# A change to a kernel

A Trainium2 kernel in raw Bass. Each change is traced through the code before it is run; then its result is given, and at the end why.

## The inputs

From the reference program:

~~~python
kernel_name = 'mk_lm_tower_d1_tok_ids768_r4_5d402c'
~~~

The reference program's inputs, by name, type and shape:

~~~text
x: int32 [2, 1024]
mask_BS_f1_0: float32 [2, 1024]
L0_tok_W3: float32 [64, 5, 3]
L0_tok_W5: float32 [64, 5, 5]
L0_tok_W7: float32 [64, 5, 7]
L0_tok_ln_gamma: float32 [192]
L0_tok_ln_beta: float32 [192]
L0_attn_qkv_w: float32 [2304, 192]
L0_attn_qkv_b: float32 [2304]
L0_attn_proj_w: float32 [192, 768]
L0_attn_proj_b: float32 [192]
L0_ffn_gumbel_weights: float32 [3]
L0_ffn_n1l_g: float32 [192]
L0_ffn_n1l_b: float32 [192]
L0_ffn_n1s_g: float32 [192]
L0_ffn_n1s_b: float32 [192]
L0_ffn_w_qkv: float32 [192, 576]
L0_ffn_w_proj: float32 [192, 192]
L0_ffn_b_proj: float32 [192]
L0_ffn_n2l_g: float32 [192]
L0_ffn_n2l_b: float32 [192]
L0_ffn_n2s_g: float32 [192]
L0_ffn_n2s_b: float32 [192]
L0_ffn_w_fc1: float32 [192, 768]
L0_ffn_b_fc1: float32 [768]
L0_ffn_w_fc2: float32 [768, 192]
L0_ffn_b_fc2: float32 [192]
~~~

## The kernel

This version passes the check below. Parts that the changes do not touch are left out, as marked.

~~~python
from contextlib import ExitStack
import concourse.bass as bass
from concourse import mybir
F32 = mybir.dt.float32
F32R = mybir.dt.float32r
BF16 = mybir.dt.bfloat16
I32 = mybir.dt.int32
ALU = mybir.AluOpType
ACT = mybir.ActivationFunctionType
AX = mybir.AxisListType
P = 128
B = 2
S = 1024
N = B * S
C = 192
CH = C - P
TB = N // P
KB = S // P
HALF = S // 2
# ... lines 20 to 23 left out
MROW = 96
KC = MROW + 2
CONV_ROWS = 99
KEEP = [C, C // 2, C // 3]
HKEEP = [H, H // 2, H // 3]
F = 4 * C
FB = F // P
NROT = 3
NP = 4
def tower(nc, a, out):
    with ExitStack() as ctx:
        def sb(name, shape, dt=F32):
            return ctx.enter_context(nc.sbuf_tensor(name, shape, dt))
        def sem(name):
            return ctx.enter_context(nc.semaphore(name))
        PS = ctx.enter_context(nc.psum_tensor("PS", [P, 8, HALF], F32))
        scoreB = [PS[:, 2 * i:2 * i + 2, :] for i in range(2)]
        rotT = [PS[:, 4 + i, :] for i in range(NROT)]
        psO = PS[:, 7, :]
        HT = sb("HT", [P, TB, C])
        XAh = sb("XAh", [P, N], F32R)
        XAl = sb("XAl", [P, N], F32R)
        XC = sb("XC", [P, N], F32R)
        BIG = sb("BIG", [P, 12288])
        QK = sb("QK", [P, 8 * S], F32R)
        PA = sb("PA", [P, 6 * S])
        TQ = sb("TQ", [P, S])
        HH = sb("HH", [P, S], F32R)
        LL = sb("LL", [P, S], F32R)
# ... lines 53 to 58 left out
        MZ = sb("MZ", [P, 2, KB, P], BF16)
        MC = sb("MC", [P, 2, KB])
        DEN = sb("DEN", [P, HALF])
        REC = sb("REC", [P, HALF])
        ORAW = sb("ORAW", [P, HALF])
        identF = sb("identF", [P, P])
# ... lines 65 to 67 left out
        MV = sb("MV", [P, 5, TB, 2])
        SD = sb("SD", [P, 5, TB])
        RS = sb("RS", [P, 5, TB])
        NB = sb("NB", [P, 5, TB])
        gcols = sb("gcols", [P, 3, B, 2, 2])
# ... lines 73 to 76 left out
        maskc = sb("maskc", [P, TB])
        vocab = sb("vocab", [P, 1])
        gw = sb("gw", [P, 3])
        b1c = sb("b1c", [P, FB])
        rows = sb("rows", [P, 5, C])
        bias1 = sb("bias1", [P, C])
        bias2 = sb("bias2", [P, B, C])
        biasM = sb("biasM", [P, B, C])
        def q_of(u):
            return QK[:, (u % 2) * S:(u % 2 + 1) * S]
        def k_of(u):
            return QK[:, (2 + u % 2) * S:(3 + u % 2) * S]
        def q2_of(u):
            return QK[:, (4 + u % 2) * S:(5 + u % 2) * S]
        def k2_of(u):
            return QK[:, (6 + u % 2) * S:(7 + u % 2) * S]
        def q3_of(u):
            return QK[:, (u % 3) * S:(u % 3 + 1) * S]
        def k3_of(u):
            return QK[:, (3 + u % 3) * S:(4 + u % 3) * S]
        def prob(i):
            return PA[:, (i % NP) * S:(i % NP + 1) * S]
        def psum_of(u):
            return PA[:, (NP + u % 2) * S:(NP + 1 + u % 2) * S]
        OT = BIG[:, :].rearrange("p (b h x n) -> p b h x n", b=B, h=PAIRS, x=2)
        Y = BIG[:, 0:TB * C].rearrange("p (t c) -> p t c", t=TB)
        NT = [BIG[:, o:o + TB * 2 * P].rearrange("p (t c) -> p t c", t=TB) for o in (TB * C, TB * C, 7168)]
# ... lines 104 to 106 left out
        HB = BIG[:, 3072:3072 + 3 * FB * HALF].rearrange("p (e m n) -> p e m n", e=3, m=FB)
        V2S = V1[:, 0, :, :].rearrange("p a b -> p (a b)")[:, 0:3 * KB * V2W].rearrange("p (u t d) -> p u t d", u=3, t=KB)
        O2U = [x[0:MROW, :].bitcast(F32).rearrange("p (g n) -> p g n", g=2) for x in (XAh, XAl)]
        R2 = [x.rearrange("p (b n) -> p b n", b=B) for x in (XC[0:MROW, :].bitcast(F32), BIG[0:MROW, 7168:9216])]
        O2 = BIG[0:MROW, 3072:3072 + 4 * S].rearrange("p (g b n) -> p g b n", g=2, b=B)
# ... lines 112 to 114 left out
        W2R = BIG[:, 9408:9408 + 6 * C]
        W2h = QK[:, 6 * S:6 * S + 6 * C]
        W2l = [QK[:, 6 * S + 6 * C:6 * S + 9 * C], WL[:, :, :, :].rearrange("p a b c -> p (a b c)")[:, 0:3 * C]]
# ... lines 118 to 123 stand in the diff
        def xbank(stage, g, c):
            return PS[:, (4 if stage else 0) + 2 * (g % 2) + c, :]
        QD = nc.dram_tensor("QD", [B, H, 2 * D2, S], F32, kind="Internal").ap()
        KD = nc.dram_tensor("KD", [B, H, 2 * D2, S], F32, kind="Internal").ap()
# ... lines 128 to 133 stand in the diff
        pool_step = sem("pool_step")
        consts = sem("consts")
        conv_in = sem("conv_in")
        conv_out = sem("conv_out")
# ... lines 138 to 145 stand in the diff
        std_ready = sem("std_ready")
# ... lines 147 to 152 stand in the diff
        wl_done = sem("wl_done")
        w_used = sem("w_used")
        b_ready = sem("b_ready")
# ... lines 156 to 166 left out
        ll_done = sem("ll_done")
        moved_b = [sem(f"moved_b{i}") for i in range(2)]
        moved_c = [sem(f"moved_c{i}") for i in range(2)]
        proj_ready = sem("proj_ready")
        proj_used = sem("proj_used")
        w_loaded = sem("w_loaded")
        q2_ready = sem("q2_ready")
        q2_high = sem("q2_high")
        q2_low = sem("q2_low")
        q2_stored = [sem(f"q2_stored{i}") for i in range(2)]
        loaded3 = [sem(f"loaded{i}") for i in range(3)]
        v2s_ready = sem("v2s_ready")
        sums_in = sem("sums_in")
        sums_out = sem("sums_out")
        o2_copied = sem("o2_copied")
        o2_stored = [sem(f"o2_stored{i}") for i in range(2)]
        o2_in = sem("o2_in")
# ... lines 184 to 189 stand in the diff
        nphase = {}
        def barrier(eng, name):
            nphase[name] = nphase.get(name, 0) + 1
            eng.drain().then_inc(phase_done, 1)
            eng.wait_ge(phase_done, 5 * nphase[name])
        block = ctx.enter_context(nc.Block())
        LN = [(HT, HT, 1e-12), (HT, NT[0], 1e-5), (HT, Y, 1e-5), (Y, NT[1], 1e-5), (Y, NT[2], 1e-5)]
# ... lines 197 to 205 stand in the diff
        def unit_tiles(j, var):
            t = []
            for i in range(KB):
# ... lines 209 to 223 left out
        BODY = sum(len(unit_tiles(j, MID)) for j in range(4))
        BODY0 = sum(len(unit_tiles(j, FIRST)) for j in range(4))
# ... lines 226 to 238 left out
        PRO2, ROT2 = 2, 2 * KB + 2
        LOADS3 = 16 * 3
        AHEAD = 10
# ... lines 242 to 248 stand in the diff
                             (WP2[:, 0, :, :].rearrange("p b c -> p (b c)"), a["wp2"]),
                             (gw[:, :], a["gw"].partition_broadcast(P)),
                             (rows[:, :, :], a["rows"].partition_broadcast(P))]:
                sp.dma_start(dst, src).then_inc(loads, 16)
            sp.dma_start(WRAW[:, :, :, :].rearrange("p a b c -> p (a b c)"), a["w1"][0]).then_inc(raw1, 16)
            sp.dma_start(qkb[:, :], a["qkb"][0]).then_inc(raw1, 16)
            def move(k, nth):
                sp.wait_ge(ll_done, nth)
                mb, mc = moved_b[k % 2], moved_c[k % 2]
                for dst, src, sem_ in [(q_of(k)[0:D1], HH[0:D1], mb), (q_of(k)[D1:P], LL[0:D1], mb),
                                       (k_of(k)[0:D1], HH[D1:P], mb), (k_of(k)[D1:P], HH[D1:P], mb),
                                       (q2_of(k)[0:D1], HH[0:D1], mc), (k2_of(k)[0:D1], LL[D1:P], mc)]:
                    sp.dma_start(dst.bitcast(F32), src.bitcast(F32)).then_inc(sem_, 16)
# ... lines 262 to 275 left out
                    sp.wait_ge(rot_ready, keys_used)
                    move(j, nth)
            body1(0, FIRST)
# ... lines 279 to 285 stand in the diff
                    .then_inc(loaded3[k % 3], 16)
                for part in range(2):
                    sp.dma_start(k3_of(k)[2 * D2 * part:2 * D2 * part + 2 * D2].bitcast(F32),
                                 KD[b, h, D2 * part:D2 * part + D2].unsqueeze(0).broadcast_to([2, D2, S]))\
                        .then_inc(loaded3[k % 3], 16)
            for n, (m, b) in enumerate(M2):
                sp.wait_ge(q2_high, 2 * n + 2)
                sp.wait_ge(q2_low, 2 * n + 2)
                dst = (QD if m < 2 else KD)[b, 6 * (m % 2):6 * (m % 2) + 6]
                sp.dma_start(dst[:, 0:D2, :], HS[n % 2][0:MROW].bitcast(F32)).then_inc(q2_stored[n % 2], 16)
                sp.dma_start(dst[:, D2:2 * D2, :], LS[n % 2][0:MROW].bitcast(F32)).then_inc(q2_stored[n % 2], 16)
# ... lines 297 to 319 left out
            def reciprocals_in(g):
                sp.wait_ge(sums_out, 64 * g + 64)
                for b in range(B):
                    sp.dma_start(R2[g][:, b, :], RD[g, b].unsqueeze(1).broadcast_to([H // 2, D2, S])).then_inc(r2_in, 16)
            def body2(it, last):
# ... lines 325 to 330 stand in the diff
                    gather(1, 0, 3)
                    sums(0)
                for j in range(7):
# ... lines 334 to 345 left out
                body2(it, False)
            body2(H // 3 - 1, True)
            for i in range(2):
# ... lines 349 to 359 stand in the diff
            sp.wait_ge(stored, 16 * TB)
            barrier(sp, "sp")
        @block.gpsimd
# ... lines 363 to 369 stand in the diff
            nc.gpsimd.tensor_copy(bias2[:, 0, :], rows[:, 3, :]).then_inc(pool_step, 1)
            nc.gpsimd.tensor_copy(biasM[:, 0, :], rows[:, 4, :]).then_inc(pool_step, 1)
            pool.wait_ge(pool_step, 5)
            for i in range(2):
                nc.gpsimd.memset(q2_of(i)[D1:P].bitcast(F32), 0.0).then_inc(consts, 1)
                nc.gpsimd.memset(k2_of(i)[D1:P].bitcast(F32), 0.0).then_inc(consts, 1)
            pool.wait_ge(consts, 6)
# ... lines 377 to 400 stand in the diff
            pool.sem_inc(psum_step, NP)
            def body1(p, var):
                for j in range(4):
                    u = 4 * p + j
                    for i in range(1, KB):
                        pool.wait_ge(rot_done, number(var, p, (j, "C", 1, i)) + 1)
                        if i == 1:
                            pool.wait_ge(rec_done, 4 * u + 4)
                            nc.gpsimd.tensor_tensor(psum_of(j), prob(0), prob(1), ALU.add).then_inc(psum_step, 1)
                        else:
                            pool.wait_ge(psum_step, NP + 7 * u + i - 1)
                            nc.gpsimd.tensor_tensor(psum_of(j), prob(i), psum_of(j), ALU.add).then_inc(psum_step, 1)
            body1(0, FIRST)
# ... lines 414 to 420 stand in the diff
                nc.gpsimd.memset(k3_of(i)[D1:P].bitcast(F32), 0.0).then_inc(consts, 1)
            pool.wait_ge(consts, 8 + 6)
# ... lines 423 to 430 stand in the diff
            pool.wait_ge(consts, 8 + 9 + 1)
            for b in range(B):
                nc.gpsimd.tensor_tensor(HT[:, KB * b:KB * b + KB, :], HT[:, KB * b:KB * b + KB, :],
                                        biasM[:, b, :].unsqueeze(1).broadcast_to([P, KB, C]), ALU.add).then_inc(ht_ready, 1)
# ... lines 435 to 440 left out
                    if not (last and j >= 3):
                        pool.wait_ge(pv_done, PV1 + KB * (6 * it + j + 1))
                        stage_v((j + 3) % 2, 3 * it + (j + 3) // 2, j)
# ... lines 444 to 462 stand in the diff
                                     scale=maskc[:, t:t + 1]).then_inc(h0_ready, 1)
            nx = [0]
            def x_parts(stage, g):
# ... lines 466 to 477 stand in the diff
                    act.wait_ge(var_ready, ITEM0[stage] + k + 1)
                    sd = SD[:, j, 4 * g:4 * g + 4]
                    nc.scalar.activation(sd, sd, ACT.Sqrt).then_inc(std_ready, 1)
                deviation(0)
                for k, (j, g) in enumerate(ITEMS[stage]):
                    if k + 1 < len(ITEMS[stage]):
# ... lines 484 to 492 stand in the diff
            act.sem_inc(o_copied, 1)
            def take(n):
                act.wait_ge(rot_ready, n + 1)
            def t_half(k, hh, hcol, n):
                take(n)
                nc.scalar.activation(TQ[:, HALF * hh:HALF * hh + HALF], rotT[k % NROT], ACT.Identity,
                                     scale=qks[:, 0:1], bias=qkbs[:, hcol:hcol + 1]).then_inc(rot_done, 1)
# ... lines 500 to 504 left out
            def m_tile(k, dst, hh, n):
                take(n)
                nc.scalar.activation(dst[MROW:MROW + 2, HALF * hh:HALF * hh + HALF], rotT[k % NROT][MROW:MROW + 2, :],
# ... lines 508 to 517 left out
            def body1(p, var):
                for j in range(4):
                    u = 4 * p + j
                    for tile in unit_tiles(j, var):
# ... lines 522 to 524 left out
                        if kind == "C":
# ... lines 526 to 529 left out
                            nc.scalar.activation(prob(i)[:, HALF * x:HALF * x + HALF], rotT[k % NROT], ACT.Exp)\
# ... lines 531 to 555 left out
            for n, (m, b) in enumerate(M2):
                for hh in range(2):
# ... lines 558 to 560 left out
                    nc.scalar.activation(HS[n % 2][0:MROW, HALF * hh:HALF * hh + HALF], PS[0:MROW, (2 * n + hh) % 4, :],
                                         ACT.Identity, scale=0.25 if m < 2 else 1.0).then_inc(q2_high, 1)
            for t in range(TB):
                act.wait_ge(q2_ready, 16 + t + 1)
                nc.scalar.activation(V2[:, t // KB, t % KB, :, 0:D2],
                                     PS[:, 4 + t % 4, 0:C].rearrange("p (h d) -> p h d", h=H), ACT.Copy)\
                    .then_inc(q2_high, 1)
            base = R1
            for hh in range(2):
                act.wait_ge(rot_ready, base + hh + 1)
                nc.scalar.activation(q3_of(0)[MROW:MROW + 2, HALF * hh:HALF * hh + HALF], rotT[hh][MROW:MROW + 2, :],
                                     ACT.Copy).then_inc(rot_done, 1)
            def body2(it, last):
                for j in range(6):
                    u = 6 * it + j
                    k = ROT2 * j + PRO2
                    for i in range(KB):
                        if i == 7:
                            if not (last and j == 5):
                                for hh in range(2):
                                    act.wait_ge(rot_ready, base + it * 6 * ROT2 + k + 1)
                                    nc.scalar.activation(q3_of(j + 1)[MROW:MROW + 2, HALF * hh:HALF * hh + HALF],
                                                         rotT[k % NROT][MROW:MROW + 2, :], ACT.Copy).then_inc(rot_done, 1)
                                    k += 1
                        for hh in range(2):
# ... lines 586 to 588 left out
                            nc.scalar.activation(prob(i)[:, HALF * hh:HALF * hh + HALF], rotT[k % NROT], ACT.Exp)\
# ... lines 590 to 595 left out
            nh = 0
            for g in range(4):
                for e in range(1 if g < 2 else 3):
                    for m in range(FB):
                        act.wait_ge(fc1_ready, nh + 1)
                        if m == 0 and g > 0:
                            act.wait_ge(fc2_ready, 4 * g)
                        nc.scalar.activation(HB[:, e, m, :], PS[:, nh % 4, :], ACT.Gelu, bias=b1c[:, m:m + 1])\
                            .then_inc(fc1_used, 1)
                        nh += 1
            barrier(act, "act")
        @block.vector
        def _(dve):
            cnt = [0]
            def link(ins):
                cnt[0] += 1
                ins.then_inc(dve_step, 1)
                dve.wait_ge(dve_step, cnt[0])
            def note(ins):
                cnt[0] += 1
                ins.then_inc(dve_step, 1)
            nx = [0]
            def x_low(stage, g):
# ... lines 619 to 631 stand in the diff
                    src, _, eps = LN[j]
                    blocks = range(4 * g, 4 * g + 4)
                    for t in blocks:
                        note(nc.vector.bn_stats(STAT[:, j, t, :], src[:, t, :]))
                    dve.wait_ge(dve_step, cnt[0])
                    for t in blocks:
                        note(nc.vector.bn_aggr(MV[:, j, t, :], STAT[:, j, t, :]))
                    dve.wait_ge(dve_step, cnt[0])
                    nc.vector.tensor_scalar(SD[:, j, 4 * g:4 * g + 4], MV[:, j, 4 * g:4 * g + 4, 1], eps, None, ALU.add)\
                        .then_inc(var_ready, 1)
                stats(0)
                for k, (j, g) in enumerate(ITEMS[stage]):
                    if k + 1 < len(ITEMS[stage]):
                        stats(k + 1)
                    cols = slice(4 * g, 4 * g + 4)
                    dve.wait_ge(std_ready, ITEM0[stage] + k + 1)
# ... lines 648 to 656 stand in the diff
            link(nc.vector.tensor_tensor(WS[64:CONV_ROWS], PA[64:CONV_ROWS, N:N + C], WS[64:CONV_ROWS].bitcast(F32),
# ... lines 658 to 663 stand in the diff
                w = WP2[0:heads, 1, 0, 0:ch]
                note(nc.vector.scalar_tensor_tensor(out=w, in0=WP2[0:heads, 0, 0, 0:ch], scalar=gw[0:heads, i:i + 1], in1=w,
                                                    op0=ALU.mult, op1=ALU.add))
                for bias, r in ((bias2, 3), (biasM, 4)):
# ... lines 668 to 681 stand in the diff
                nc.vector.tensor_copy(WH[:, :, :, :], WRAW[:, :, :, :]).then_inc(wh_done, 1)
                dve.wait_ge(wh_done, 2 * p + 2)
                nc.vector.tensor_tensor(WL[:, :, :, :], WRAW[:, :, :, :], WH[:, :, :, :].bitcast(F32), ALU.subtract)\
                    .then_inc(wl_done, 1)
            def parts(u, n):
# ... lines 687 to 689 left out
                nc.vector.tensor_tensor(LL[:, :], TQ[:, :], HH[:, :].bitcast(F32), ALU.subtract).then_inc(ll_done, 1)
# ... lines 691 to 699 left out
            def split_max(k, u, n):
# ... lines 701 to 703 left out
                nc.vector.tensor_tensor(MZ[:, k % 2, :, MROW + 1], MC[:, k % 2, :], MZ[:, k % 2, :, MROW], ALU.subtract)\
# ... lines 705 to 720 left out
            def outputs(u, jj, pp):
                dve.wait_ge(o_copied, u + 2)
                dve.wait_ge(rec_done, 8 + 4 * (u + 1))
                for lo in range(2):
                    half = lo if jj % 2 == 0 else 1 - lo
                    s = slice(D1 * lo, D1 * lo + D1)
                    dst = OT[s, jj // 2, pp, half, :] if isinstance(pp, int) else \
                        OT[s, jj // 2, bass.ds(pp, 1), half, :].rearrange("p a n -> p (a n)")
                    nc.vector.tensor_tensor(dst, ORAW[s, :], REC[s, :], ALU.mult).then_inc(ot_done, 1)
# ... lines 730 to 764 left out
            def before1(j, g):
                if j == 2:
                    for t in range(4 * g, 4 * g + 4):
                        dve.wait_ge(proj_ready, t + 2)
# ... lines 769 to 775 stand in the diff
                ins.then_inc(proj_used, 1)
            dve.wait_ge(ht_ready, 1)
            layer_norms(1, before1)
            dve.wait_ge(w_loaded, 16)
            link(nc.vector.tensor_copy(W2h, W2R))
            for i in range(2):
                s = slice(3 * C * i, 3 * C * i + 3 * C)
                nc.vector.tensor_tensor(W2l[i], W2R[:, s], W2h[:, s].bitcast(F32), ALU.subtract).then_inc(wl_done, 1)
            for n, (m, b) in enumerate(M2):
                for hh in range(2):
# ... lines 786 to 788 left out
                    s = slice(HALF * hh, HALF * hh + HALF)
                    nc.vector.scalar_tensor_tensor(out=LS[n % 2][0:MROW, s], in0=PS[0:MROW, (2 * n + hh) % 4, :],
                                                   scalar=0.25 if m < 2 else 1.0, in1=HS[n % 2][0:MROW, s].bitcast(F32),
                                                   op0=ALU.mult, op1=ALU.subtract).then_inc(q2_low, 1)
# ... lines 793 to 819 left out
            def scale_outputs(g):
                dve.wait_ge(o2_in, (64, 96)[g])
                dve.wait_ge(r2_in, 32 * (g + 1))
                for b in range(B):
                    nc.vector.tensor_tensor(O2[:, g, b, :], O2U[b][:, g, :], R2[g][:, b, :], ALU.mult).then_inc(ot_done, 1)
# ... lines 825 to 830 left out
            body2(H // 3 - 1, True)
            for b in range(B):
                note(nc.vector.tensor_tensor(Y[:, KB * b:KB * b + KB, :], Y[:, KB * b:KB * b + KB, :],
# ... lines 834 to 840 stand in the diff
            link(nc.vector.tensor_tensor(Ml, raw, Mh.bitcast(F32), ALU.subtract))
            scale_outputs(1)
            dve.wait_ge(dve_step, cnt[0])
            note(nc.vector.memset(Zh[64:MROW].bitcast(F32), 0.0))
            note(nc.vector.memset(Zl[64:MROW].bitcast(F32), 0.0))
            note(nc.vector.tensor_copy(Zh[0:64], Mh[0:64, 0:F].bitcast(F32)))
            note(nc.vector.tensor_copy(Zl[0:64], Ml[0:64, 0:F].bitcast(F32)))
            def before2(j, g):
                for t in range(4 * g, 4 * g + 4):
                    dve.wait_ge(proj_ready, TB + 1 + t + 1)
                    note_used(nc.vector.tensor_tensor(Y[:, t, :], PS[:, t % 4, 0:C], Y[:, t, :], ALU.add))
# ... lines 852 to 858 stand in the diff
        @block.tensor
        def _(pe):
            pe.wait_ge(conv_in, 1)
            pe.wait_ge(dve_step, 2)
            WS = HH[0:CONV_ROWS, 0:C]
            for t in range(TB):
                pe.matmul(PS[:, t // 2, 256 * (t % 2):256 * (t % 2) + C], QK[0:CONV_ROWS, P * t:P * t + P], WS,
                          start=True, stop=True).then_inc(conv_out, 1)
            pe.wait_ge(h0_ready, TB)
            for p in range(PAIRS):
                mm = pe.matmul(PS[:, 7, 0:C], bvc[:, p:p + 1].broadcast_to([P, P]), WP1[:, 0, p, :],
                               start=(p == 0), stop=(p == PAIRS - 1))
            mm.then_inc(proj_ready, 1)
            nx = [0]
            def transpose(stage, g):
                nx[0] += 1
                pe.wait_ge(twice_done, nx[0])
                if g >= 2:
                    pe.wait_ge(xt_high, 2 * (nx[0] - 2))
                for tb in range(4):
                    cols = slice(P * tb, P * tb + P)
                    pe.transpose(xbank(stage, g, 0)[:, cols], NT[stage][:, 4 * g + tb, 0:P], identF[:, :])
                    mm = pe.transpose(xbank(stage, g, 1)[:, cols], NT[stage][:, 4 * g + tb, P:2 * P], identF[:, :])
# ... lines 882 to 888 stand in the diff
            def a_tile(k, b, hd, hh):
                for c, (x, w, r) in enumerate(CHUNKS):
                    mm = pe.matmul(rotT[k % NROT], w[:, r, hd, :], x[:, S * b + HALF * hh:S * b + HALF * hh + HALF],
                                   start=(c == 0), stop=(c == len(CHUNKS) - 1))
                mm.then_inc(rot_ready, 1)
            def v_tile(k, b, part):
                for x_, t in enumerate(VBLK[part]):
                    for c, (x, w, r) in enumerate(CHUNKS):
                        mm = pe.matmul(rotT[k % NROT][:, P * x_:P * x_ + P], x[:, S * b + P * t:S * b + P * t + P],
                                       w[:, r, 2, :], start=(c == 0), stop=(c == len(CHUNKS) - 1))
                mm.then_inc(rot_ready, 1)
            def m_tile(k, j, hh):
                for i in range(4):
                    mm = pe.matmul(rotT[k % NROT][:, P * i:P * i + P], MZ[:, j % 2, 4 * hh + i, :], identB[:, :],
                                   start=True, stop=True)
                mm.then_inc(rot_ready, 1)
            def b_tile(q, k_, i, n):
                pe.wait_ge(rowmax, n - 1)
                for hh in range(2):
                    mm = pe.matmul(scoreB[i % 2][:, hh, :], q[:, P * i:P * i + P], k_[:, HALF * hh:HALF * hh + HALF],
                                   start=True, stop=True)
                mm.then_inc(b_ready, 1)
            pe.wait_ge(wl_done, 1)
            pe.wait_ge(bias_ready, 1)
# ... lines 913 to 920 left out
            for i in range(KB):
                if i < 2:
                    for hh in range(2):
                        mm = pe.matmul(scoreB[i % 2][:, hh, :], q_of(0)[:, P * i:P * i + P],
                                       k_of(0)[:, HALF * hh:HALF * hh + HALF], start=True, stop=True)
                    mm.then_inc(b_ready, 1)
# ... lines 927 to 934 left out
            def pv(j, i, u):
# ... lines 936 to 938 left out
                for lo in range(2):
                    half = lo if odd == 0 else 1 - lo
                    mm = pe.matmul(psO[D1 * lo:D1 * lo + D1, :], V1[:, b, i, D1 * odd:D1 * odd + D1],
                                   prob(i)[:, HALF * half:HALF * half + HALF], start=(i == 0), stop=(i == KB - 1))
                mm.then_inc(pv_done, 1)
            def den(k, j, u):
                pe.wait_ge(psum_step, NP + 7 * (u + 1))
                for lo in range(2):
                    half = lo if j % 2 == 0 else 1 - lo
                    mm = pe.matmul(rotT[k % NROT][D1 * lo:D1 * lo + D1, :], ones[:, :],
                                   psum_of(j)[:, HALF * half:HALF * half + HALF], start=True, stop=True)
                mm.then_inc(rot_ready, 1)
            def body1(p, var):
                for j in range(4):
# ... lines 953 to 955 left out
                    for i in range(KB):
# ... lines 957 to 962 left out
                        for tile in (t for t in unit_tiles(j, var) if t[0] == i):
                            _, kind, x, owner = tile
# ... lines 965 to 970 left out
                            if kind == "C":
# ... lines 972 to 975 left out
                                cols = slice(HALF * x, HALF * x + HALF)
                                pe.matmul(rotT[k % NROT], k_[:, P * i:P * i + P], q[:, cols], start=True, stop=False)
                                pe.matmul(rotT[k % NROT], k2[0:KC, P * i:P * i + P], q2[0:KC, cols], start=False, stop=True)\
# ... lines 979 to 1007 left out
            for t in range(TB):
# ... lines 1009 to 1013 left out
                for p in range(PAIRS):
                    mm = pe.matmul(PS[:, t % 4, 0:C], OT[:, b, p, half, P * blk:P * blk + P], WP1[:, half, p, :],
                                   start=(p == 0), stop=(p == PAIRS - 1))
                mm.then_inc(proj_ready, 1)
            pe.wait_ge(rot_done, R1)
# ... lines 1019 to 1025 stand in the diff
                m, b = M2[n // 2]
                if n >= 4:
                    pe.wait_ge(q2_low, n - 3)
                for c, (x, w, o) in enumerate(CH2):
                    mm = pe.matmul(PS[0:MROW, n % 4, :], w[:, o + MROW * m:o + MROW * m + MROW],
                                   x[:, S * b + HALF * (n % 2):S * b + HALF * (n % 2) + HALF], start=(c == 0), stop=(c == 4))
                mm.then_inc(q2_ready, 1)
            for t in range(TB):
                if t >= 4:
                    pe.wait_ge(q2_high, 16 + t - 3)
                for c, (x, w, o) in enumerate(CH2):
                    mm = pe.matmul(PS[:, 4 + t % 4, 0:C], x[:, P * t:P * t + P], w[:, o + 2 * C:o + 3 * C],
                                   start=(c == 0), stop=(c == 4))
                mm.then_inc(q2_ready, 1)
# ... lines 1040 to 1051 left out
            def pv2(j, i, u):
# ... lines 1053 to 1055 left out
                for g in range(4):
                    mm = pe.matmul(psO[32 * g:32 * g + V2W, 0:256], V2S[:, j % 3, i, :], prob(i)[:, 256 * g:256 * g + 256],
                                   start=(i == 0), stop=(i == KB - 1))
                mm.then_inc(pv_done, 1)
            def body2(it, last):
                base = R1 + it * 6 * ROT2
                for j in range(6):
                    u = 6 * it + j
                    k = ROT2 * j + PRO2
                    for i in range(KB):
# ... lines 1066 to 1077 left out
                        for hh in range(2):
                            pe.wait_ge(rot_done, base + k - NROT + 1)
                            mm = pe.matmul(rotT[k % NROT], k3_of(j)[0:KC, P * i:P * i + P],
                                           q3_of(j)[0:KC, HALF * hh:HALF * hh + HALF], start=True, stop=True)
                            mm.then_inc(rot_ready, 1)
# ... lines 1083 to 1100 left out
            def proj2(t, g):
                b, blk = t // KB, t % KB
                return pe.matmul(PS[:, t % 4, 0:C], O2[:, g, b, P * blk:P * blk + P], WP2[:, b, g, :],
# ... lines 1104 to 1107 left out
            for t in range(TB):
                if t >= 4:
                    pe.wait_ge(proj_used, TB + t - 3)
                    proj2(t, 0)
# ... lines 1112 to 1124 stand in the diff
                for e in evals:
                    chunks = (FULL, HALFW, THIRD)[e]
                    for m in range(FB):
                        if nh >= 4:
                            pe.wait_ge(fc1_used, nh - 3)
                        for c, (x, w, o) in enumerate(chunks):
                            mm = pe.matmul(PS[:, nh % 4, :], w[:, o + P * m:o + P * m + P], x[:, HALF * g:HALF * g + HALF],
                                           start=(c == 0), stop=(c == len(chunks) - 1))
# ... lines 1133 to 1149 stand in the diff
    import numpy as np
    import concourse.bacc as bacc
    from concourse.bass_utils import run_bass_kernel_spmd
# ... lines 1153 to 1155 left out
    ids = np.full((B, S + 6), -1, np.int32)
    ids[:, 3:3 + S] = x["x"]
    win = np.full((CONV_ROWS, B, S), -1, np.int32)
    convw = np.zeros((CONV_ROWS, C), f32)
    vocab = np.full((P, 1), -2, f32)
    for at in (0, 64):
        for tap in range(7):
            for v in range(5):
                r = at + 5 * tap + v
                win[r] = ids[:, tap:tap + S]
                vocab[r] = v
# ... lines 1167 to 1172 left out
    arrays["vocab"] = vocab
    arrays["mask"] = x["mask_BS_f1_0"].reshape(TB, P).T
    arrays["ident"] = np.eye(P, dtype=f32)
# ... lines 1176 to 1179 left out
    for s_, n_ in ((1, "n1"), (2, "n2")):
        for b, z in enumerate("ls"):
            for k, gb in enumerate("gb"):
                g[:, s_, b, :, k] = by_chunk(x[f"L0_ffn_{n_}{z}_{gb}"])
    arrays["gcols"] = g.reshape(P, -1)
# ... lines 1185 to 1188 left out
    for h in range(H):
        r = slice(D1 * h, D1 * h + D1)
# ... lines 1191 to 1203 left out
    arrays["gw"] = x["L0_ffn_gumbel_weights"]
    arrays["rows"] = np.stack([x[n] for n in ("L0_tok_ln_gamma", "L0_tok_ln_beta", "L0_attn_proj_b", "L0_ffn_b_proj", "L0_ffn_b_fc2")])
    arrays["w2qkv"] = by_chunk(x["L0_ffn_w_qkv"]).reshape(P, -1)
    arrays["wfc1"] = by_chunk(x["L0_ffn_w_fc1"]).reshape(P, -1)
    arrays["b1c"] = x["L0_ffn_b_fc1"].reshape(FB, P).T
    arrays["wfc2"] = x["L0_ffn_w_fc2"].reshape(FB, P, C).transpose(1, 0, 2).reshape(P, -1)
# ... lines 1210 to 1215 left out
    return r.results[0]["out"].reshape(B, S, C)
~~~

## The check

Each version is built for the chip and then run in the instruction-level simulator with its race detector on. The run must end, and the outputs must be finite and agree with the reference within bounds. A version can fail by a data race, a semaphore race, a deadlock, NaN or inf, wrong values, a read of memory that it has not written, or a refusal by the build. The simulator fills memory that was never written with NaN and refuses most reads of bytes that still belong to an earlier tile. The race detector takes semaphore waits and drains, with what follows from them, as order. Queue order serves between TensorE's matmuls and transposes, except in the row-tile case below; on another engine it does not order a compute instruction's write after an earlier compute instruction's read, whatever the distance. It also counts as data races, when nothing orders them, two engines on one PSUM bank and 32-partition quadrant, reads included; two matmuls from different row tiles of one tiling mode into one bank and quadrant; and two Pool instructions in which different Q7 cores both read or both write the same 16 partitions, the cores being counted from each operand's start partition. A wait on an engine's compute instruction covers its earlier compute instructions. Most reads of SBUF or PSUM bytes last written under another tensor's name are refused, padding included.

## Change 1, to the kernel above

~~~diff
--- before.py
+++ after.py
@@ -118,6 +118,8 @@
         HS = [HH[:, :], PA[:, 4 * S:5 * S].bitcast(F32R)]
         LS = [LL[:, :], PA[:, 5 * S:6 * S].bitcast(F32R)]
         M2 = [(m, b) for m in (0, 2, 1, 3) for b in range(B)]
+        WF1 = PA[:, 4 * S:4 * S + 2 * F]
+        WF2 = PA[:, 0:FB * C]
         def xs(stage, g, c):
             at = PA[:, 4 * S:6 * S] if stage == 0 else V1[:, :, :, :].rearrange("p b t d -> p (b t d)")
             return at[:, (2 * (g % 2) + c) * HALF:(2 * (g % 2) + c + 1) * HALF]
@@ -128,6 +130,7 @@
         OD = nc.dram_tensor("OD", [B, H, V2W, S], F32, kind="Internal").ap()
         RD = nc.dram_tensor("RD", [2, B, H // 2, S], F32, kind="Internal").ap()
         phase_done = sem("phase_done")
+        conv_loads = sem("conv_loads")
         loads = sem("loads")
         dve_step = sem("dve_step")
         act_step = sem("act_step")
@@ -138,8 +141,9 @@
         h0_ready = sem("h0_ready")
         bias_ready = sem("bias_ready")
         rs_ready = sem("rs_ready")
-        norm_done = sem("norm_done")
-        affine_done = sem("affine_done")
+        norm_act = sem("norm_act")
+        norm_dve = sem("norm_dve")
+        xc_low = sem("xc_low")
         twice_done = sem("twice_done")
         ht_ready = sem("ht_ready")
         var_ready = sem("var_ready")
@@ -147,6 +151,7 @@
         tr_done = sem("tr_done")
         xt_high = sem("xt_high")
         xt_t = sem("xt_t")
+        xt_t2 = sem("xt_t2")
         xt_low = sem("xt_low")
         raw1 = sem("raw1")
         wh_done = sem("wh_done")
@@ -184,6 +189,7 @@
         r2_in = sem("r2_in")
         fc1_ready = sem("fc1_ready")
         fc1_used = sem("fc1_used")
+        mixed = sem("mixed")
         fc2_ready = sem("fc2_ready")
         fc2_used = sem("fc2_used")
         stored = sem("stored")
@@ -197,9 +203,14 @@
         DOUBLE = [(0, 0), (0, 1), (1, 0), (0, 2), (1, 1), (0, 3), (1, 2), (1, 3)]
         ITEMS = [[(j, g) for j, g in DOUBLE], [(2 + j, g) for j, g in DOUBLE], [(4, g) for g in range(4)]]
         ITEM0 = [0, 8, 16]
+        ITEM0X = [0, 4, 8]
         TAKE = [{4: [0], 6: [1], 7: [2, 3]}, {4: [0], 6: [1], 7: [2, 3]}, {1: [0], 2: [1], 3: [2, 3]}]
-        def normed(stage, j, g):
-            return 4 * (ITEM0[stage] + ITEMS[stage].index((j, g)) + 1)
+        def wait_normed(eng, stage, j, g):
+            done = [i for st in ITEMS[:stage] for i in st] + ITEMS[stage][:ITEMS[stage].index((j, g)) + 1]
+            of_token = sum(i[0] == 0 for i in done)
+            eng.wait_ge(norm_dve, 4 * of_token + 2 * (len(done) - of_token))
+            if j > 0:
+                eng.wait_ge(norm_act, 2 * (len(done) - of_token))
         BSLOT = [0, 0, 1, 2, 2, 2, 1, 0]
         PRO = 9
         FIRST, MID, LAST = range(3)
@@ -242,7 +253,9 @@
         @block.sync
         def _(sp):
             for dst, src in [(PA[0:CONV_ROWS, 0:N].bitcast(I32), a["windows"]), (PA[0:CONV_ROWS, N:N + C], a["convw"]),
-                             (vocab[:, :], a["vocab"]), (maskc[:, :], a["mask"]), (identF[:, :], a["ident"]),
+                             (vocab[:, :], a["vocab"])]:
+                sp.dma_start(dst, src).then_inc(conv_loads, 16)
+            for dst, src in [(maskc[:, :], a["mask"]), (identF[:, :], a["ident"]),
                              (gcols[:, :, :, :, :].rearrange("p a b c d -> p (a b c d)"), a["gcols"]),
                              (qks[:, :], a["qks"]), (bvc[:, :], a["bvc"]), (b1c[:, :], a["b1c"]),
                              (WP1[:, :, :, :].rearrange("p a b c -> p (a b c)"), a["wp1"]),
@@ -279,7 +292,7 @@
             with sp.Fori(1, PAIRS - 1) as p:
                 body1(p, MID)
             body1(PAIRS - 1, LAST)
-            sp.wait_ge(norm_done, normed(1, 3, 3))
+            wait_normed(sp, 1, 3, 3)
             sp.dma_start(W2R, a["w2qkv"]).then_inc(w_loaded, 16)
             def load3(b, h, k):
                 sp.dma_start(q3_of(k)[0:4 * D2].bitcast(F32), QD[b, h].unsqueeze(0).broadcast_to([2, 2 * D2, S]))\
@@ -325,6 +338,7 @@
                 def reg(value):
                     return value if last else sp.snap(value)
                 if last:
+                    sp.dma_start(WF1, a["wfc1"]).then_inc(w_loaded, 16)
                     for i in range(2):
                         sp.wait_ge(o2_stored[i], 64 + 64 * 9)
                     gather(0, 0, 6)
@@ -349,11 +363,9 @@
                 sp.wait_ge(o2_stored[i], 64 * (H + 1))
             gather(1, 3, 6)
             sums(1)
-            sp.dma_start(PA[:, 4 * FB * C:4 * FB * C + 2 * F], a["wfc1"]).then_inc(w_loaded, 16)
-            sp.wait_ge(w_loaded, 32)
             reciprocals_out(1)
             reciprocals_in(1)
-            sp.dma_start(PA[:, 0:FB * C], a["wfc2"]).then_inc(w_loaded, 16)
+            sp.dma_start(WF2, a["wfc2"]).then_inc(w_loaded, 16)
             for t in range(TB):
                 sp.wait_ge(fc2_used, t + 1)
                 sp.dma_start(out[P * t:P * t + P, :], HT[:, t, :]).then_inc(stored, 16)
@@ -363,7 +375,7 @@
         def _(pool):
             nc.gpsimd.memset(ones[:, :], 1.0).then_inc(consts, 1)
             nc.gpsimd.memset(MZ[:, :, :, :], 0.0).then_inc(consts, 1)
-            pool.wait_ge(loads, 16 * 13)
+            pool.wait_ge(loads, 16 * 10)
             nc.gpsimd.tensor_scalar(WP2[:, 1, :, :], WP2[:, 0, :, :], gw[0:MROW, 0:1], None, ALU.mult).then_inc(pool_step, 1)
             nc.gpsimd.tensor_scalar(bias2[:, 1, :], rows[:, 3, :], gw[:, 0:1], None, ALU.mult).then_inc(pool_step, 1)
             nc.gpsimd.tensor_scalar(biasM[:, 1, :], rows[:, 4, :], gw[:, 0:1], None, ALU.mult).then_inc(pool_step, 1)
@@ -377,24 +389,25 @@
             for i in range(2):
                 nc.gpsimd.memset(k2_of(i)[MROW:MROW + 2].bitcast(F32), 1.0).then_inc(consts, 1)
             pool.wait_ge(consts, 8)
-            naff = [0]
-            def affine(g):
-                pool.wait_ge(norm_done, normed(0, 0, g))
-                blocks = HT[:, 4 * g:4 * g + 4, :]
-                for r, op in ((0, ALU.mult), (1, ALU.add)):
-                    naff[0] += 1
-                    nc.gpsimd.tensor_tensor(blocks, blocks, rows[:, r, :].unsqueeze(1).broadcast_to([P, 4, C]), op)\
-                        .then_inc(affine_done, 1)
-                    pool.wait_ge(affine_done, naff[0])
             def twice(stage, j, g):
-                pool.wait_ge(norm_done, normed(stage, j, g))
+                wait_normed(pool, stage, j, g)
                 blocks = NT[stage][:, 4 * g:4 * g + 4, :]
                 nc.gpsimd.tensor_copy(blocks[:, :, C:2 * P], blocks[:, :, P:C]).then_inc(twice_done, 1)
-            for j, g in ITEMS[0]:
-                if j == 0:
-                    affine(g)
-                else:
-                    twice(0, 1, g)
+            def chunk_low(stage, g):
+                n = ITEM0X[stage] + g + 1
+                cols = slice(HALF * g, HALF * g + HALF)
+                pool.wait_ge(xt_high, 2 * n)
+                nc.gpsimd.tensor_tensor(XC[64:P, cols], xs(stage, g, 1)[64:P], XC[64:P, cols].bitcast(F32), ALU.subtract)\
+                    .then_inc(xc_low, 1)
+                pool.wait_ge(xc_low, n)
+            def x_work(stage, j):
+                for g in range(4):
+                    twice(stage, j, g)
+                    pool.wait_ge(twice_done, 4 * stage + g + 1)
+                    if g:
+                        chunk_low(stage, g - 1)
+                chunk_low(stage, 3)
+            x_work(0, 1)
             pool.wait_ge(bias_ready, 1)
             nc.gpsimd.tensor_tensor(HT[:, :, :], HT[:, :, :], bias1[:, :].unsqueeze(1).broadcast_to([P, TB, C]), ALU.add)\
                 .then_inc(ht_ready, 1)
@@ -414,7 +427,7 @@
             with pool.Fori(1, PAIRS - 1) as p:
                 body1(p, MID)
             body1(PAIRS - 1, LAST)
-            pool.wait_ge(norm_done, normed(1, 2, 0))
+            wait_normed(pool, 1, 2, 0)
             pool.wait_ge(psum_step, NP + 7 * 2 * H)
             for i in range(3):
                 nc.gpsimd.memset(q3_of(i)[D1:P].bitcast(F32), 0.0).then_inc(consts, 1)
@@ -423,8 +436,7 @@
             for i in range(3):
                 nc.gpsimd.memset(k3_of(i)[MROW:MROW + 2].bitcast(F32), 1.0).then_inc(consts, 1)
             pool.wait_ge(consts, 8 + 9)
-            for g in range(4):
-                twice(1, 3, g)
+            x_work(1, 3)
             pool.wait_ge(tr_done, 8)
             nc.gpsimd.memset(V2[:, :, :, :, D2:V2W], 1.0).then_inc(consts, 1)
             pool.wait_ge(q2_high, 16 + TB)
@@ -444,19 +456,13 @@
             with pool.Fori(0, H // 3 - 1) as it:
                 body2(it, False)
             body2(H // 3 - 1, True)
-            pool.wait_ge(w_loaded, 48)
-            w = PA[:, 0:FB * C]
-            for i in range(3):
-                nc.gpsimd.tensor_scalar(PA[:, (i + 1) * FB * C:(i + 2) * FB * C], w, gw[:, i:i + 1], None, ALU.mult)\
-                    .then_inc(pool_step, 1)
-            for g in range(4):
-                twice(2, 4, g)
+            x_work(2, 4)
             pool.wait_ge(ht_ready, 3)
             nc.gpsimd.tensor_tensor(HT[:, :, :], HT[:, :, :], Y[:, :, :], ALU.add).then_inc(ht_ready, 1)
             barrier(pool, "pool")
         @block.scalar
         def _(act):
-            act.wait_ge(loads, 16 * 13)
+            act.wait_ge(loads, 16 * 10)
             for t in range(TB):
                 act.wait_ge(conv_out, t // 2 * 2 + 2)
                 nc.scalar.activation(HT[:, t, :], PS[:, t // 2, 256 * (t % 2):256 * (t % 2) + C], ACT.Identity,
@@ -466,12 +472,13 @@
                 nx[0] += 1
                 act.wait_ge(tr_done, nx[0])
                 if g >= 2:
-                    act.wait_ge(xt_low, 2 * (nx[0] - 2))
+                    act.wait_ge(xt_low, nx[0] - 2)
                 cols = slice(HALF * g, HALF * g + HALF)
-                for c, dst in ((0, XAh), (1, XC)):
-                    for to, s_ in ((xs(stage, g, c), xt_t), (dst[:, cols], xt_high)):
-                        nc.scalar.activation(to, xbank(stage, g, c), ACT.Identity, scale=gcols[:, stage, g // 2, c, 0:1],
-                                             bias=gcols[:, stage, g // 2, c, 1:2]).then_inc(s_, 1)
+                for c, to, s_ in ((0, xs(stage, g, 0), xt_t), (0, XAh[:, cols], xt_high), (1, XC[:, cols], xt_high)):
+                    if c == 1:
+                        act.wait_ge(xt_t2, nx[0])
+                    nc.scalar.activation(to, xbank(stage, g, c), ACT.Identity, scale=gcols[:, stage, g // 2, c, 0:1],
+                                         bias=gcols[:, stage, g // 2, c, 1:2]).then_inc(s_, 1)
             def layer_norms(stage):
                 def deviation(k):
                     j, g = ITEMS[stage][k]
@@ -484,9 +491,9 @@
                         deviation(k + 1)
                     act.wait_ge(rs_ready, ITEM0[stage] + k + 1)
                     src, dst, _ = LN[j]
-                    for t in range(4 * g, 4 * g + 4):
+                    for t in range(4 * g, 4 * g + (0 if j == 0 else 2)):
                         nc.scalar.activation(dst[:, t, 0:C], src[:, t, :], ACT.Identity, scale=RS[:, j, t:t + 1],
-                                             bias=NB[:, j, t:t + 1]).then_inc(norm_done, 1)
+                                             bias=NB[:, j, t:t + 1]).then_inc(norm_act, 1)
                     for g_ in TAKE[stage].get(k, []):
                         x_parts(stage, g_)
             layer_norms(0)
@@ -619,13 +626,32 @@
                 nx[0] += 1
                 n = nx[0]
                 cols = slice(HALF * g, HALF * g + HALF)
+                dve.wait_ge(tr_done, n)
+                if g >= 2:
+                    dve.wait_ge(xc_low, n - 2)
+                nc.vector.tensor_scalar(xs(stage, g, 1), xbank(stage, g, 1), gcols[:, stage, g // 2, 1, 0:1],
+                                        gcols[:, stage, g // 2, 1, 1:2], ALU.mult, ALU.add).then_inc(xt_t2, 1)
                 dve.wait_ge(xt_high, 2 * n - 1)
                 nc.vector.tensor_tensor(XAl[:, cols], xs(stage, g, 0), XAh[:, cols].bitcast(F32), ALU.subtract)\
                     .then_inc(xt_low, 1)
-                dve.wait_ge(xt_high, 2 * n)
-                nc.vector.tensor_tensor(XC[64:P, cols], xs(stage, g, 1)[64:P], XC[64:P, cols].bitcast(F32), ALU.subtract)\
-                    .then_inc(xt_low, 1)
             def layer_norms(stage, before):
+                def normalise(j, g):
+                    src, dst, _ = LN[j]
+                    if j == 0:
+                        for step in range(2):
+                            for t in range(4 * g, 4 * g + 4):
+                                ins = nc.vector.scalar_tensor_tensor(
+                                    out=HT[:, t, :], in0=HT[:, t, :], scalar=(MV[:, j, t, 0:1], RS[:, j, t:t + 1])[step],
+                                    in1=rows[:, step, :], op0=(ALU.subtract, ALU.mult)[step], op1=(ALU.mult, ALU.add)[step])
+                                if step == 0:
+                                    note(ins)
+                                else:
+                                    ins.then_inc(norm_dve, 1)
+                            dve.wait_ge(dve_step, cnt[0])
+                    else:
+                        for t in range(4 * g + 2, 4 * g + 4):
+                            nc.vector.tensor_scalar(dst[:, t, 0:C], src[:, t, :], MV[:, j, t, 0:1], RS[:, j, t:t + 1],
+                                                    ALU.subtract, ALU.mult).then_inc(norm_dve, 1)
                 def stats(k):
                     j, g = ITEMS[stage][k]
                     before(j, g)
@@ -648,9 +674,10 @@
                     link(nc.vector.reciprocal(RS[:, j, cols], SD[:, j, cols]))
                     nc.vector.scalar_tensor_tensor(out=NB[:, j, cols], in0=MV[:, j, cols, 0], scalar=-1.0, in1=RS[:, j, cols],
                                                    op0=ALU.mult, op1=ALU.mult).then_inc(rs_ready, 1)
+                    normalise(j, g)
                     for g_ in TAKE[stage].get(k, []):
                         x_low(stage, g_)
-            dve.wait_ge(loads, 16 * 13)
+            dve.wait_ge(conv_loads, 16 * 3)
             E = QK[0:CONV_ROWS, 0:N]
             WS = HH[0:CONV_ROWS, 0:C]
             link(nc.vector.tensor_copy(WS, PA[0:CONV_ROWS, N:N + C]))
@@ -658,6 +685,7 @@
                                          ALU.subtract))
             nc.vector.tensor_scalar(E, PA[0:CONV_ROWS, 0:N].bitcast(I32), vocab[0:CONV_ROWS, 0:1], None, ALU.is_equal)\
                 .then_inc(conv_in, 1)
+            dve.wait_ge(loads, 16 * 10)
             link(nc.vector.tensor_copy(identB[:, :], identF[:, :]))
             dve.wait_ge(pool_step, 5)
             for i, heads, ch in ((1, HKEEP[1] * D2, KEEP[1]), (2, HKEEP[2] * D2, KEEP[2])):
@@ -668,14 +696,14 @@
                     note(nc.vector.scalar_tensor_tensor(out=bias[:, 1, 0:ch], in0=rows[:, r, 0:ch], scalar=gw[:, i:i + 1],
                                                         in1=bias[:, 1, 0:ch], op0=ALU.mult, op1=ALU.add))
                 dve.wait_ge(dve_step, cnt[0])
-            dve.wait_ge(proj_ready, 1)
-            nc.vector.tensor_tensor(bias1[:, :], PS[:, 7, 0:C], rows[:, 2, :], ALU.add).then_inc(bias_ready, 1)
             def before0(j, g):
                 if j == 0:
                     dve.wait_ge(h0_ready, 4 * g + 4)
                 else:
-                    dve.wait_ge(affine_done, 2 * g + 2)
+                    wait_normed(dve, 0, 0, g)
             layer_norms(0, before0)
+            dve.wait_ge(proj_ready, 1)
+            nc.vector.tensor_tensor(bias1[:, :], PS[:, 7, 0:C], rows[:, 2, :], ALU.add).then_inc(bias_ready, 1)
             def split_w(p):
                 dve.wait_ge(raw1, 32 * p + 32)
                 nc.vector.tensor_scalar(qkbs[:, :], qkb[:, :], qks[:, 0:1], None, ALU.mult).then_inc(wh_done, 1)
@@ -769,7 +797,7 @@
                         note_used(nc.vector.tensor_tensor(HT[:, t, :], PS[:, t % 4, 0:C], HT[:, t, :], ALU.add))
                     dve.wait_ge(proj_used, used[0])
                 else:
-                    dve.wait_ge(norm_done, normed(1, 2, g))
+                    wait_normed(dve, 1, 2, g)
             used = [0]
             def note_used(ins):
                 used[0] += 1
@@ -834,7 +862,7 @@
                                              bias2[:, b, :].unsqueeze(1).broadcast_to([P, KB, C]), ALU.add))
             sums_to_reciprocals(1)
             dve.wait_ge(w_loaded, 32)
-            raw = PA[:, 4 * FB * C:4 * FB * C + 2 * F]
+            raw = WF1
             Mh, Ml = QK[:, 0:2 * F], QK[:, 2 * F:4 * F]
             Zh, Zl = QK[0:MROW, 4 * F:5 * F], QK[0:MROW, 5 * F:6 * F]
             link(nc.vector.tensor_copy(Mh, raw))
@@ -852,7 +880,22 @@
                 dve.wait_ge(proj_used, used[0])
             layer_norms(2, before2)
             dve.wait_ge(ht_ready, 4)
+            nh = 0
             for t in range(TB):
+                g = t // 4
+                if t % 4 == 0:
+                    for e in range(3) if g >= 2 else ():
+                        for m in range(FB):
+                            h_ = HB[:, e, m, :]
+                            dve.wait_ge(fc1_used, FB * (2 + 3 * (g - 2) + e) + m + 1)
+                            if e == 0:
+                                ins = nc.vector.tensor_scalar(h_, h_, gw[:, 0:1], None, ALU.mult)
+                            else:
+                                dve.wait_ge(mixed, nh - FB + 1)
+                                ins = nc.vector.scalar_tensor_tensor(out=h_, in0=h_, scalar=gw[:, e:e + 1],
+                                                                     in1=HB[:, e - 1, m, :], op0=ALU.mult, op1=ALU.add)
+                            ins.then_inc(mixed, 1)
+                            nh += 1
                 dve.wait_ge(fc2_ready, t + 1)
                 nc.vector.tensor_tensor(HT[:, t, :], PS[:, 4 + t % 4, 0:C], HT[:, t, :], ALU.add).then_inc(fc2_used, 1)
             barrier(dve, "dve")
@@ -882,7 +925,8 @@
                 mm.then_inc(tr_done, 1)
             for g in range(4):
                 transpose(0, g)
-            pe.wait_ge(xt_low, 8)
+            pe.wait_ge(xt_low, 4)
+            pe.wait_ge(xc_low, 4)
             def free(n):
                 pe.wait_ge(rot_done, n - NROT + 1)
             CHUNKS = [(XAh, WH, 0), (XAl, WH, 0), (XAh, WL, 0), (XC, WH, 1), (XC, WL, 1)]
@@ -1019,7 +1063,8 @@
             pe.wait_ge(o_copied, 1 + 2 * H)
             for g in range(4):
                 transpose(1, g)
-            pe.wait_ge(xt_low, 16)
+            pe.wait_ge(xt_low, 8)
+            pe.wait_ge(xc_low, 8)
             CH2 = [(XAh, W2h, 0), (XAl, W2h, 0), (XAh, W2l[0], 0), (XC, W2h, 3 * C), (XC, W2l[1], 0)]
             pe.wait_ge(wl_done, PAIRS + 2)
             for n in range(16):
@@ -1112,13 +1157,14 @@
                 proj2(t, 1).then_inc(proj_ready, 1)
             for g in range(4):
                 transpose(2, g)
-            pe.wait_ge(xt_low, 24)
+            pe.wait_ge(xt_low, 12)
+            pe.wait_ge(xc_low, 12)
             Mh, Ml = QK[:, 0:2 * F], QK[:, 2 * F:4 * F]
             Zh, Zl = QK[0:MROW, 4 * F:5 * F], QK[0:MROW, 5 * F:6 * F]
             FULL = [(XAh, Mh, 0), (XAl, Mh, 0), (XAh, Ml, 0), (XC, Mh, F), (XC, Ml, F)]
             HALFW = [(XAh[0:MROW], Mh[0:MROW], 0), (XAl[0:MROW], Mh[0:MROW], 0), (XAh[0:MROW], Ml[0:MROW], 0)]
             THIRD = [(XAh[0:MROW], Zh, 0), (XAl[0:MROW], Zh, 0), (XAh[0:MROW], Zl, 0)]
-            pe.wait_ge(pool_step, 5 + 3)
+            pe.wait_ge(w_loaded, 48)
             nh = 0
             for g in range(4):
                 evals = [0] if g < 2 else [0, 1, 2]
@@ -1133,17 +1179,17 @@
                         mm.then_inc(fc1_ready, 1)
                         nh += 1
                 pe.wait_ge(fc1_used, nh)
+                parts_ = [(0, 0, C)] if g < 2 else [(2, 0, KEEP[2]), (1, KEEP[2], KEEP[1]), (0, KEEP[1], C)]
+                if g >= 2:
+                    pe.wait_ge(mixed, 3 * FB * (g - 1))
                 for tb in range(4):
                     t = 4 * g + tb
                     if t >= 4:
                         pe.wait_ge(fc2_used, t - 3)
-                    for e in evals:
-                        ch = KEEP[e]
-                        w0 = 0 if g < 2 else (e + 1) * FB * C
+                    for e, c0, c1 in parts_:
                         for m in range(FB):
-                            mm = pe.matmul(PS[:, 4 + tb, 0:ch], HB[:, e, m, P * tb:P * tb + P],
-                                           PA[:, w0 + C * m:w0 + C * m + ch], start=(e == 0 and m == 0),
-                                           stop=(e == evals[-1] and m == FB - 1), skip_group_check=True)
+                            mm = pe.matmul(PS[:, 4 + tb, c0:c1], HB[:, e, m, P * tb:P * tb + P],
+                                           WF2[:, C * m + c0:C * m + c1], start=(m == 0), stop=(m == FB - 1))
                     mm.then_inc(fc2_ready, 1)
             barrier(pe, "pe")
 def kernel(**inputs):
~~~

### Trace

1. Hunks in order.
 - Aliases WF1 = PA cols 4096..5631 and WF2 = PA cols 0..1151.
 - New semaphores conv_loads, norm_act, norm_dve, xc_low, xt_t2, mixed; norm_done and affine_done go.
 - `wait_normed` replaces `normed`.
 - SP: first three loads go to conv_loads, the other ten stay on loads. The wfc1 load moves to the start of the last `body2`. `sp.wait_ge(w_loaded, 32)` goes before the wfc2 load.
 - Pool: affine removed, `chunk_low` and `x_work` added, weight scaling removed.
 - ACT: two blocks per item, and one fewer read of xbank c=1.
 - DVE: `normalise`, xs chunk 1, later bias1, mixing of HB.
 - PE: new waits, and fc2 in column ranges.

2. Loads. Thirteen transfers split as 3 and 10, and the waits are 48 and 160. The conv path reads PA and vocab after `conv_loads, 16 * 3`. DVE waits for `loads, 16 * 10` before identF, gw and rows. PE reaches bvc and WP1 through h0_ready, which ACT raises after its own loads wait. Each count is a total, so partial arrivals cannot meet it.

3. Does `wait_normed` count right? Token items give 4 norm_dve. Others give 2 norm_act and 2 norm_dve. For (0,0,0): norm_dve 4. For (1,2,0): 9 items, 4 of token, so norm_dve 26 and norm_act 10. For (1,3,3): 40 and 24, which are the totals of 16 items. These match.

4. Token norm in place: step 0 is (x - mean) * gamma, step 1 is * RS + beta, with rows 0 and 1 as gamma and beta. Between them stands `dve.wait_ge(dve_step, cnt[0])`. bn_stats reads of HT were waited for in `stats`. Stats of (1,0) run at k=1 after normalise(0,0) at k=0, and of (1,3) at k=6 after (0,3) at k=5. Pool's bias add to HT comes after it has waited for both engines' norms. Closed.

5. Stage 1 writes Y over OT. Item (2,0) writes cols 0..767, which reach into half 1 of pair 0, read by tokens 4 to 7. `stats(1)` comes before normalise(0) and waits `proj_ready` up to t=7, value 9. Those PE reads are done. In stage 2, NT[2] at 7168 overlaps R2[1]; DVE has waited for proj_ready, which follows PE's use of the scaled outputs. No race there.

6. xbank c=1 has two readers, DVE and ACT. DVE reads after tr_done n and raises xt_t2; ACT does `act.wait_ge(xt_t2, nx[0])`. The two reads do not overlap. PE reuses the bank pair after xt_high 2*(nx-2), whose second increment follows xt_t2. The xs chunk-1 slot for g=2 waits `xc_low, n - 2`, so Pool's read is done. ACT's chunk-0 slot waits xt_low nx-2. Pool's in-place XC subtract follows xt_high 2n. Final waits are 4, 8, 12 for both semaphores.

7. Can Pool and DVE block each other? Pool: twice 0, twice 1, low 0, twice 2, low 1, twice 3, low 2, low 3. Low 0 needs ACT at k=4, which needs tr_done 1 and xt_t2 1, given by twice 0 and DVE at k=4. Twice 2 needs item k=6, and DVE takes g=2 only at k=7, with xc_low 1 needed. In stage 2, twice 1 needs k=1 and TAKE starts at k=1. No cycle.

8. Mixing: g=2, e=0 waits fc1_used 13..18 with FB=6. e=1 waits mixed nh-5: at nh=6 that is 1, the increment of HB[0] block 0. PE waits mixed 18, then 36. HB[2] holds all three terms, HB[1] two, HB[0] one; columns 0..63, 64..95, 96..191 use them in turn, which gives the right sum. Three ranges in one bank run one after the other, each closed before the next start. The Trainium skill says a first matmul clears bits and not data, so finished columns stay. ACT's g=3 writes wait fc2_ready 12, which PE raises after mixed 18. Good.

9. WF1 space: prob slots end at col 4095, and phase 1's sums and HS[1]/LS[1] come earlier. The waits on q2_stored before load3 are left out. WF2 sits over prob(0) and prob(1), and its load stays after the same gathers. Nothing printed conflicts.

10. w_loaded. Increments: W2R to 16, wfc1 to 32, wfc2 to 48. DVE does `dve.wait_ge(w_loaded, 32)` before `nc.vector.tensor_copy(Mh, raw)`; before the change SP itself waited for 32 before issuing wfc2. Is wfc1 complete, or DVE past its wait, when SP issues wfc2 now? SP's printed steps between are the o2_stored waits, gathers, sums, `reciprocals_out(1)` and `sp.wait_ge(sums_out, 64 * g + 64)`. None is on w_loaded. The sums chain can tie SP only to DVE's `sums_to_reciprocals(1)`, which stands before DVE's w_loaded wait. So wfc2 can be in flight while DVE still waits for 32.

11. The Trainium skill (DMA: Bandwidth & Descriptors) says a DMA raises its semaphore by up to 16 separate engine increments, completion is not FIFO per issuing engine, and two DMAs in flight on one semaphore let the wait pass early. With W2R at 16, 10 from wfc1 and 6 from wfc2 make 32 with WF1 still partly unwritten. The later `pe.wait_ge(w_loaded, 48)` is a total and is sound; the 32 is not.

12. Weighing: data paths, banks, counts and mixing hold on the printed lines. The wait for 32 can be met by increments of two unordered DMAs, on every schedule as far as order goes, though the long gap makes the actual bytes likely present. The expected first report is a semaphore race at w_loaded. The remaining doubt is a left-out SP wait or a checker that is lenient about this pair.

Verdict before the run: it fails with a semaphore race (chance of passing: 15 in 100).

### Result

The version failed with a semaphore race.

~~~text
SemaphoreRace: SP (I-574) increments semaphore 147:w_loaded from 32 to 48 and is not ordered after DVE (I-5274)'s wait for it >= 32, which can be met by SP (I-497) (incremented it to 32) and also by this update: on hardware the wait may pass after either.
~~~

## Trying a fix

Steps 10 and 11 found this fault: I-574 is the wfc2 load raising `w_loaded` from 32 to 48, I-497 the wfc1 load, and I-5274 DVE's wait for 32. Putting the removed SP wait for 32 before wfc2 orders its increment after those counted.

~~~diff
--- before.py
+++ after.py
@@ -366,4 +366,5 @@
             reciprocals_out(1)
             reciprocals_in(1)
+            sp.wait_ge(w_loaded, 32)
             sp.dma_start(WF2, a["wfc2"]).then_inc(w_loaded, 16)
             for t in range(TB):
~~~

SP now issues wfc2 only once the W2R and wfc1 loads have delivered all 32, so none of its increments can stand in for theirs at DVE's wait. The early wfc1 load stays. Both counted loads are issued earlier on SP, so the wait cannot deadlock, and PE's 48 remains the total. The remaining risk is a second fault hidden behind this one, such as WF1's space in left-out lines; the printed waits show none. Chance of passing: 86 in 100.

The patched version passed the check.

The run confirms that an SP wait for 32 before the wfc2 load cures the race, though no chip ran it. One of the change's deletions is taken back: SP is held there and the wfc2 load cannot overlap the wfc1 load. The early wfc1 issue stays. A semaphore of its own for the wfc2 load, awaited by PE in place of 48, would spare that wait.

## Why change 1 failed

An increment that a wait did not count is safe when it is ordered after the wait, or after the increments that the wait counted; the failing version gave neither. The message reports the missing order after the wait, and the Trainium skill's DMA page gives the basis of the rule: the engines of one DMA finish independently. Before the change, SP's own wait before the wfc2 load supplied the second order.

On a chip the wait could pass with part of WF1 unwritten. The long gap after wfc1 is issued makes this unlikely, but no printed wait excludes it; not run.

The trace in hindsight. Steps 10 and 11 decided it.

Step 1's "two blocks per item" for ACT is loose: ACT normalises no block of the token items (j=0), as step 3 counts. Its "goes before the wfc2 load" must be read as deleted: the change removes that SP wait, as step 10 says.

The result settles the doubt about a left-out SP wait or a lenient checker. Step 9 rested partly on left-out lines about the reuse of PA; the patched version keeps that placement and passed. The trace named no second fault, and the run showed none.

To carry over. When a change removes or alters the order between increments of one semaphore, check every wait for at least an intermediate count: an increment that the wait did not count, but that can stand in for one it counted, must be ordered after the wait or after the increments that the wait counted, or go to a semaphore of its own, or the wait must be for the total.
